# Moving the expert-output stores to the slot table from the sync engine's queue to the scalar engine's queue, with new landing bookkeeping

A Trainium2 kernel in raw Bass, reviewed for correctness before it was run.

## The reference

~~~python
import numpy as np
import jax
import jax.numpy as jnp
def _softmax(x, axis=-1):
    return jax.nn.softmax(x, axis=axis)
def _gelu(x):
    return jax.nn.gelu(x, approximate=True)
def _silu(x):
    return jax.nn.silu(x)
def _sigmoid(x):
    return jax.nn.sigmoid(x)
def _layernorm(x, axis=-1, eps=1e-05):
    m = jnp.mean(x, axis=axis, keepdims=True)
    v = jnp.var(x, axis=axis, keepdims=True)
    return (x - m) / jnp.sqrt(v + eps)
def _scatter_add(tgt, idx, src, axis=0):
    return tgt.at[idx].add(src)
def _segment_sum(src, seg, n):
    return jax.ops.segment_sum(src, seg, n)
kernel_name = 'mk_macaron_d1_jaxref_r8_19df3a'
def setup_inputs(seed: int=0):
    np.random.seed(seed)
    _w = jnp.asarray
    def _L0_attn_setup():
        import jax, jax.numpy as jnp
        import numpy as np
        EMBED = 256
        HEADS = 16
        HEAD_DIM = EMBED // HEADS
        CHUNK = 128
        BASE = 10000.0
        EPS = 1e-06
        def _alibi_log_decay(h):
            slopes = 2.0 ** (-8.0 * (jnp.arange(h, dtype=jnp.float32) + 1.0) / h)
            return -slopes
        def _lrpe_rotate(x):
            b, n, h, d = x.shape
            half = d // 2
            theta = BASE ** (-2.0 * jnp.arange(half, dtype=jnp.float32) / d)
            ang = jnp.arange(n, dtype=jnp.float32)[:, None] * theta[None, :]
            cos = jnp.cos(ang)[None, :, None, :]
            sin = jnp.sin(ang)[None, :, None, :]
            x1, x2 = (x[..., :half], x[..., half:])
            return jnp.concatenate([x1 * cos - x2 * sin, x1 * sin + x2 * cos], axis=-1)
        def _lightning_attn(q, k, v, log_lam):
            b, n, h, d = q.shape
            C = CHUNK
            nc = n // C
            qc = q.reshape(b, nc, C, h, d).transpose(1, 0, 2, 3, 4)
            kc = k.reshape(b, nc, C, h, d).transpose(1, 0, 2, 3, 4)
            vc = v.reshape(b, nc, C, h, d).transpose(1, 0, 2, 3, 4)
            i = jnp.arange(C, dtype=jnp.float32)
            diff = i[:, None] - i[None, :]
            D = jnp.where(diff[None] >= 0, jnp.exp(log_lam[:, None, None] * diff[None]), 0.0)
            decay_q = jnp.exp(log_lam[None, :] * (i[:, None] + 1.0))
            decay_k = jnp.exp(log_lam[None, :] * (C - 1.0 - i[:, None]))
            lam_C = jnp.exp(log_lam * C)
            def step(S, qkv):
                qi, ki, vi = qkv
                scores = jnp.einsum('bthd,bshd->bhts', qi, ki) * D[None]
                o_intra = jnp.einsum('bhts,bshd->bthd', scores, vi)
                o_inter = jnp.einsum('bthd,bhde->bthe', qi * decay_q[None, :, :, None], S)
                S_new = lam_C[None, :, None, None] * S + jnp.einsum('bshd,bshe->bhde', ki * decay_k[None, :, :, None], vi)
                return (S_new, o_intra + o_inter)
            S0 = jnp.zeros((b, h, d, d), q.dtype)
            _, o = jax.lax.scan(step, S0, (qc, kc, vc))
            return o.transpose(1, 0, 2, 3, 4).reshape(b, n, h, d)
        def _gated_group_rmsnorm(o, gate, weight):
            b, n, d = o.shape
            x = o * jax.nn.sigmoid(gate)
            xg = x.reshape(b, n, HEADS, HEAD_DIM)
            ms = jnp.mean(xg * xg, axis=-1, keepdims=True)
            xg = xg * jax.lax.rsqrt(ms + EPS)
            return xg.reshape(b, n, d) * weight
        key = jax.random.key(seed)
        ks = jax.random.split(key, 8)
        b, n, d = (2, 256, EMBED)
        std = 0.02
        return {'x': jax.random.normal(ks[0], (b, n, d), jnp.float32), 'Wq': jax.random.normal(ks[1], (d, d), jnp.float32) * std, 'Wk': jax.random.normal(ks[2], (d, d), jnp.float32) * std, 'Wv': jax.random.normal(ks[3], (d, d), jnp.float32) * std, 'Wo': jax.random.normal(ks[4], (d, d), jnp.float32) * std, 'Wg1': jax.random.normal(ks[5], (d, HEAD_DIM), jnp.float32) * std, 'Wg2': jax.random.normal(ks[6], (HEAD_DIM, d), jnp.float32) * std, 'norm_weight': jnp.ones((d,), jnp.float32)}
    _L0_attn_in = _L0_attn_setup()
    def _L0_ffn_setup():
        import jax, jax.numpy as jnp
        import numpy as np
        N_GROUP = 8
        TOPK_GROUP = 3
        TOP_K = 6
        ROUTED_SCALE = 1.0
        key = jax.random.key(seed)
        ks = jax.random.split(key, 8)
        B, S, H, I, E = (2, 256, 256, 128, 32)
        SI = 2 * I
        s = 0.02
        return {'hidden_states': jax.random.normal(ks[0], (B, S, H), jnp.float32), 'gate_weight': jax.random.normal(ks[1], (E, H), jnp.float32) * s, 'w1': jax.random.normal(ks[2], (E, I, H), jnp.float32) * s, 'w2': jax.random.normal(ks[3], (E, H, I), jnp.float32) * s, 'w3': jax.random.normal(ks[4], (E, I, H), jnp.float32) * s, 'sw1': jax.random.normal(ks[5], (SI, H), jnp.float32) * s, 'sw2': jax.random.normal(ks[6], (H, SI), jnp.float32) * s, 'sw3': jax.random.normal(ks[7], (SI, H), jnp.float32) * s}
    _L0_ffn_in = _L0_ffn_setup()
    _d = {'L0_attn_x': _L0_attn_in['x'], 'L0_attn_Wq': _L0_attn_in['Wq'], 'L0_attn_Wk': _L0_attn_in['Wk'], 'L0_attn_Wv': _L0_attn_in['Wv'], 'L0_attn_Wo': _L0_attn_in['Wo'], 'L0_attn_Wg1': _L0_attn_in['Wg1'], 'L0_attn_Wg2': _L0_attn_in['Wg2'], 'L0_attn_norm_weight': _L0_attn_in['norm_weight'], 'L0_ffn_gate_weight': _L0_ffn_in['gate_weight'], 'L0_ffn_w1': _L0_ffn_in['w1'], 'L0_ffn_w2': _L0_ffn_in['w2'], 'L0_ffn_w3': _L0_ffn_in['w3'], 'L0_ffn_sw1': _L0_ffn_in['sw1'], 'L0_ffn_sw2': _L0_ffn_in['sw2'], 'L0_ffn_sw3': _L0_ffn_in['sw3']}
    _x0 = _d['L0_attn_x']
    _d['L0_attn_x'] = jax.random.normal(jax.random.fold_in(jax.random.key(seed), 1), (2, 1024, 256), dtype=_x0.dtype)
    del _x0
    return _d
def reference(L0_attn_x, L0_attn_Wq, L0_attn_Wk, L0_attn_Wv, L0_attn_Wo, L0_attn_Wg1, L0_attn_Wg2, L0_attn_norm_weight, L0_ffn_gate_weight, L0_ffn_w1, L0_ffn_w2, L0_ffn_w3, L0_ffn_sw1, L0_ffn_sw2, L0_ffn_sw3):
    def _L0_attn_ref(x, Wq, Wk, Wv, Wo, Wg1, Wg2, norm_weight):
        import jax, jax.numpy as jnp
        import numpy as np
        EMBED = 256
        HEADS = 16
        HEAD_DIM = EMBED // HEADS
        CHUNK = 128
        BASE = 10000.0
        EPS = 1e-06
        def _alibi_log_decay(h):
            slopes = 2.0 ** (-8.0 * (jnp.arange(h, dtype=jnp.float32) + 1.0) / h)
            return -slopes
        def _lrpe_rotate(x):
            b, n, h, d = x.shape
            half = d // 2
            theta = BASE ** (-2.0 * jnp.arange(half, dtype=jnp.float32) / d)
            ang = jnp.arange(n, dtype=jnp.float32)[:, None] * theta[None, :]
            cos = jnp.cos(ang)[None, :, None, :]
            sin = jnp.sin(ang)[None, :, None, :]
            x1, x2 = (x[..., :half], x[..., half:])
            return jnp.concatenate([x1 * cos - x2 * sin, x1 * sin + x2 * cos], axis=-1)
        def _lightning_attn(q, k, v, log_lam):
            b, n, h, d = q.shape
            C = CHUNK
            nc = n // C
            qc = q.reshape(b, nc, C, h, d).transpose(1, 0, 2, 3, 4)
            kc = k.reshape(b, nc, C, h, d).transpose(1, 0, 2, 3, 4)
            vc = v.reshape(b, nc, C, h, d).transpose(1, 0, 2, 3, 4)
            i = jnp.arange(C, dtype=jnp.float32)
            diff = i[:, None] - i[None, :]
            D = jnp.where(diff[None] >= 0, jnp.exp(log_lam[:, None, None] * diff[None]), 0.0)
            decay_q = jnp.exp(log_lam[None, :] * (i[:, None] + 1.0))
            decay_k = jnp.exp(log_lam[None, :] * (C - 1.0 - i[:, None]))
            lam_C = jnp.exp(log_lam * C)
            def step(S, qkv):
                qi, ki, vi = qkv
                scores = jnp.einsum('bthd,bshd->bhts', qi, ki) * D[None]
                o_intra = jnp.einsum('bhts,bshd->bthd', scores, vi)
                o_inter = jnp.einsum('bthd,bhde->bthe', qi * decay_q[None, :, :, None], S)
                S_new = lam_C[None, :, None, None] * S + jnp.einsum('bshd,bshe->bhde', ki * decay_k[None, :, :, None], vi)
                return (S_new, o_intra + o_inter)
            S0 = jnp.zeros((b, h, d, d), q.dtype)
            _, o = jax.lax.scan(step, S0, (qc, kc, vc))
            return o.transpose(1, 0, 2, 3, 4).reshape(b, n, h, d)
        def _gated_group_rmsnorm(o, gate, weight):
            b, n, d = o.shape
            x = o * jax.nn.sigmoid(gate)
            xg = x.reshape(b, n, HEADS, HEAD_DIM)
            ms = jnp.mean(xg * xg, axis=-1, keepdims=True)
            xg = xg * jax.lax.rsqrt(ms + EPS)
            return xg.reshape(b, n, d) * weight
        b, n, d = x.shape
        q = (x @ Wq).reshape(b, n, HEADS, HEAD_DIM)
        k = (x @ Wk).reshape(b, n, HEADS, HEAD_DIM)
        v = (x @ Wv).reshape(b, n, HEADS, HEAD_DIM)
        q = jax.nn.silu(q)
        k = jax.nn.silu(k)
        q = _lrpe_rotate(q)
        k = _lrpe_rotate(k)
        log_lam = _alibi_log_decay(HEADS)
        o = _lightning_attn(q, k, v, log_lam).reshape(b, n, d)
        gate = x @ Wg1 @ Wg2
        o = _gated_group_rmsnorm(o, gate, norm_weight)
        return o @ Wo
    def _L0_ffn_ref(hidden_states, gate_weight, w1, w2, w3, sw1, sw2, sw3):
        import jax, jax.numpy as jnp
        import numpy as np
        N_GROUP = 8
        TOPK_GROUP = 3
        TOP_K = 6
        ROUTED_SCALE = 1.0
        B, S, H = hidden_states.shape
        x = hidden_states.reshape(-1, H)
        T = x.shape[0]
        E = gate_weight.shape[0]
        logits = x.astype(jnp.float32) @ gate_weight.astype(jnp.float32).T
        scores = jax.nn.softmax(logits, axis=-1)
        per_group = E // N_GROUP
        group_scores = scores.reshape(T, N_GROUP, per_group).max(axis=-1)
        _, group_idx = jax.lax.top_k(group_scores, TOPK_GROUP)
        group_mask = jax.nn.one_hot(group_idx, N_GROUP, dtype=scores.dtype).sum(axis=1)
        score_mask = jnp.repeat(group_mask, per_group, axis=1)
        tmp_scores = jnp.where(score_mask > 0, scores, 0.0)
        topk_weight, topk_idx = jax.lax.top_k(tmp_scores, TOP_K)
        topk_weight = topk_weight / (topk_weight.sum(axis=-1, keepdims=True) + 1e-20)
        topk_weight = topk_weight * ROUTED_SCALE
        combine = jnp.zeros((T, E), scores.dtype).at[jnp.arange(T)[:, None], topk_idx].add(topk_weight)
        def body(acc, ws):
            ew1, ew2, ew3, ce = ws
            h = jax.nn.silu(x @ ew1.T) * (x @ ew3.T)
            return (acc + ce[:, None] * (h @ ew2.T), None)
        y, _ = jax.lax.scan(body, jnp.zeros_like(x), (w1, w2, w3, combine.T))
        shared = jax.nn.silu(x @ sw1.T) * (x @ sw3.T) @ sw2.T
        return (y + shared).reshape(B, S, H)
    x = L0_attn_x
    x = x + 0.5 * _L0_ffn_ref(_layernorm(x, axis=-1), L0_ffn_gate_weight, L0_ffn_w1, L0_ffn_w2, L0_ffn_w3, L0_ffn_sw1, L0_ffn_sw2, L0_ffn_sw3)
    x = x + _L0_attn_ref(_layernorm(x, axis=-1), L0_attn_Wq, L0_attn_Wk, L0_attn_Wv, L0_attn_Wo, L0_attn_Wg1, L0_attn_Wg2, L0_attn_norm_weight)
    x = x + 0.5 * _L0_ffn_ref(_layernorm(x, axis=-1), L0_ffn_gate_weight, L0_ffn_w1, L0_ffn_w2, L0_ffn_w3, L0_ffn_sw1, L0_ffn_sw2, L0_ffn_sw3)
    return x
_drawn_inputs = setup_inputs
def setup_inputs(seed=0):
    import zlib
    import numpy as np
    out = dict(_drawn_inputs(seed))
    spreads = {'L0_attn_norm_weight': (1.0, 0.2)}
    factors = {'L0_attn_Wg1': 8.0,
     'L0_attn_Wg2': 8.0,
     'L0_ffn_gate_weight': 8.0,
     'L0_ffn_w1': 8.0,
     'L0_ffn_w2': 8.0,
     'L0_ffn_w3': 8.0,
     'L0_ffn_sw1': 3.466,
     'L0_ffn_sw2': 3.456,
     'L0_ffn_sw3': 3.446}
    for name, (base, spread) in spreads.items():
        noise = np.random.default_rng([zlib.crc32(name.encode()), seed]).standard_normal(out[name].shape)
        drawn = base * np.exp(spread * noise) if base else spread * noise
        out[name] = jnp.asarray(drawn.astype(out[name].dtype))
    for name, factor in factors.items():
        out[name] = (out[name] * factor).astype(out[name].dtype)
    return out
~~~

## The kernel before

This version passed the check below.

Parts that the change does not touch are left out, as marked.

~~~python
import itertools
import numpy as np
import concourse.bass as bass
from concourse import mybir
from contextlib import ExitStack
F32 = mybir.dt.float32
F16 = mybir.dt.float16
I32 = mybir.dt.int32
ALU = mybir.AluOpType
ACT = mybir.ActivationFunctionType
AX = mybir.AxisListType
P = 128
B, N, H = 2, 1024, 256
T = B * N
NT = T // P
KC = H // P
E, I = 32, 128
NG, TOPG, TOPK = 8, 3, 6
EG = E // NG
SI = 256
HEADS, HD = 16, 16
HC = P // HD
CH = N // P
ST = (T * TOPK + E * (P - 1)) // P
ST += ST % 2
NQ = ST // 2
NB = T * TOPK // P
NP = NB // 2
RR = 36
SPAN = (RR + 1) * P
LN_EPS, RMS_EPS = 1e-5, 1e-6
WE = KC * 2 * I
WG = EG * WE
RX = 8
EDGE = 8
AHEAD = 4
FILLS, FILL = 6, 8
EARLY = 2
GONE = 6
REST = TOPK - EARLY
ADDS = REST + EARLY - 1
RY = 2
RA = 2 * RY
KEEP = 28
RO = 4
PADG, PADE = 2 * NG - TOPG, E + 8 - TOPK
TB, KS = 512, SI // P
QKV = 3 * H
SLOT = 48
SPARE = 32
RB = 2
NOW, LATE = (0, 2), (1, 3)
# ... lines 53 to 60 left out
CONST, CONST_W = constant_layout()
OWN, OWN_W = CONST["odd"][0], CONST_W - CONST["odd"][0]
def begun(value):
    return not isinstance(value, int) or value > 0
def last_of(value, most):
    return min(value, most) if isinstance(value, int) else value
def hold(eng, sem, value, held):
    eng.wait_ge(sem, value)
    eng.sem_inc(held, 1)
class Chain:
    def __init__(self, eng, sem):
# ... lines 72 to 83 left out
def program(nc, x_in, w13_in, w2_in, gate_in, sw13_in, sw2_in, wqkv_in, wg1_in, wg2_in, wo_in, nw_in,
            const_in, turn_in, out, table, y_table, columns_table):
    ctx = ExitStack()
    with ctx:
        def sb(name, shape, dt=F32):
            return ctx.enter_context(nc.sbuf_tensor(name, shape, dt))
        def sem(name):
            return ctx.enter_context(nc.semaphore(name))
        bank = [ctx.enter_context(nc.psum_tensor(f"bank{i}", [P, 512], F32)) for i in range(8)]
# ... lines 93 to 101 left out
        s_c, s_big, s_shared = sem("s_c"), sem("s_big"), sem("s_shared")
        s_held, s_half, s_fill = sem("s_held"), sem("s_half"), sem("s_fill")
        s_again = [sem(f"s_again{n}") for n in range(T // TB)]
        s_rows, s_yst = [sem(f"s_rows{u}") for u in range(RX)], [sem(f"s_yst{u}") for u in range(RY)]
        e_xp, e_in, e_xt, e_h, e_s, e_g, e_gp, e_gt, e_yp, e_y = (
            sem(f"e_{n}") for n in ("xp", "in", "xt", "h", "s", "g", "gp", "gt", "yp", "y"))
        ch, chp = Chain(nc.vector, sem("s_ch")), Chain(nc.gpsimd, sem("s_chp"))
# ... lines 109 to 121 left out
        N_BIG = NG + NG // 2
# ... lines 123 to 134 left out
        def ffn(f):
            with ExitStack() as mem:
                combine, share = (mem.enter_context(nc.sbuf_tensor(f"{n}_{f}", [P, NT * TOPK], dt))
                                  for n, dt in (("combine", I32), ("share", F32)))
                ring, sw13, sw2 = (mem.enter_context(nc.sbuf_tensor(f"{n}_{f}", [P, width], F32)) for n, width in (
                    ("ring", KC * SPAN), ("sw13", KC * 2 * SI), ("sw2", KS * H)))
                if f == 0:
# ... lines 142 to 145 left out
                    back_ok = [ctx.enter_context(nc.semaphore(f"a_back{b}")) for b in range(RB)]
                    def gather_rows(j, b):
                        for k in range(REST):
                            col = (j // B + b * CH) * TOPK + k
                            nc.gpsimd.indirect_dma_start(
                                out=back[j % RB][:, k * H:(k + 1) * H], out_offset=None, in_=y_table,
                                in_offset=bass.IndirectOffsetOnAxis(ap=combine[:, col:col + 1], axis=0)
                            ).then_inc(back_ok[j % RB], 16)
                    all_there, shared = moe(f, combine, share, ring, area, sw13, sw2)
                    attention(share, back, back_ok, gather_rows, all_there, shared, area, sw13, sw2, staged, ring)
                else:
                    moe(f, combine, share, ring, None, sw13, sw2)
        def moe(f, combine, share, ring, area, sw13, sw2):
            with ExitStack() as mem:
                def sb(name, shape, dt=F32):
                    return mem.enter_context(nc.sbuf_tensor(f"{name}_{f}", shape, dt))
                def sem(name):
                    return ctx.enter_context(nc.semaphore(f"{name}_{f}"))
# ... lines 164 to 172 left out
                at = list(itertools.accumulate([0, P, 2 * P, P, E, E, E, E, E, E, 6 * NT, NT * 8, W6, W6,
                                                P // 2, P // 2, W6 // 2, W6 // 2]))
                ones, own, most, start, end, few, count, first_row, pad, st, top_slot, *others = (
                    mids[:, a:b] for a, b in itertools.pairwise(at))
                inti, intj = (a.bitcast(I32) for a in others[:2])
# ... lines 178 to 182 left out
                else:
                    y = [sb(f"ey{u}", [P, 4 * H]) for u in range(RY)]
                    products = GONE * WE
                    s1, *gTs = [w13[:, products + n * KS * TB:products + (n + 1) * KS * TB] for n in range(3)]
                    spare = (NB % RR + 1) * P
                    again = [ring[:, a:a + KC * TB] for a in (spare, spare + KC * TB, SPAN + spare, 0)]
                    returned = [back[:, i * H:(i + 1) * H] for i in range(KEEP)] + spared
                slots, which = sb("slots", [P, NB], I32), sb("which", [P, 2 * ST], I32)
                last_of_column = sb("lastcol", [P, 1], I32)
                top = sb("top", [P, NT * 8])
# ... lines 193 to 195 left out
                red, red2 = sb("red", [P, NT]), sb("red2", [P, NT])
                low, first_token, lap = sb("low", [P, NG - TOPG]), sb("first_token", [P, 1]), sb("lap", [P, 2])
                msk16 = back[:, NT * H + 3 * E16:NT * H + 3 * E16 + E16 // 2].bitcast(F16) if f else sb("msk16", [P, E16], F16)
                parts, taken = [], 0
# ... lines 200 to 216 left out
                s_last = [sem(f"s_last{q}") for q in range(4)] if f else []
                s_there, s_add = sem("s_there"), sem("s_add")
                s_out, s_here = (sem("s_out"), None) if f else (None, sem("s_here"))
                bT, bPos, bL, bIdx = bank[0:2], bank[1], bank[2], bank[3]
                bS, bYs = (bank[0:4], bank[4:8]) if f else (bank[4:8], (bank[0], bank[2], bank[6], bank[7]))
                its = range(T // TB) if f else NOW
                bX, bH, bG, bY = bank[0:2], bank[2:4], bank[4:6], bank[6:8]
                done, read = f * NQ, f * NP
                def v3(ap, k):
                    return ap.rearrange("p (t k) -> p t k", k=k)
# ... lines 227 to 232 left out
                with nc.Block() as block:
                    @block.sync
                    def _(sp):
                        if f == 0:
                            load_small(sp)
                        sp.dma_start(sw13[:, :], sw13_in).then_inc(s_shared, 16)
                        sp.dma_start(sw2[:, :], sw2_in).then_inc(s_shared, 16)
                        tables = table.rearrange("(q t p) h -> q p t h", q=4, p=P)
                        for q in range(4):
                            sp.wait_ge(s_xn, (q + 1) * NT // 4)
                            sp.dma_start(tables[q], xn[:, q * NT // 4 * H:(q + 1) * NT // 4 * H].rearrange(
                                "p (t h) -> p t h", h=H)).then_inc(s_st, 16)
                        if f == 1:
                            sp.wait_ge(s_xt, NT)
                            sp.dma_start(columns_table, xnT[:, :]).then_inc(s_st, 16)
                        if f == 0:
                            sp.wait_ge(s_xt, NT)
                            sp.dma_start(
                                columns_table[:, 0:KC * len(LATE) * TB].rearrange("p (k i t) -> p k i t", k=KC, t=TB),
                                xnT[:, :].rearrange("p (k i t) -> p k i t", k=KC, t=TB)[:, :, LATE[0]::2, :]).then_inc(s_st, 16)
                            load_experts(sp)
                            sp.wait_ge(s_big, N_BIG * 16)
                        def store(it, u):
                            m = it * RY + u
                            sp.wait_ge(e_y, done + m * 2 + 2)
                            sp.dma_start(y_table.rearrange("(p t) h -> p t h", t=ST)[:, bass.ds(m * 4, 4), :],
                                         y[u].rearrange("p (t h) -> p t h", h=H)).then_inc(s_yst[u], 16)
                            if f == 1 or u > 0:
                                sp.wait_ge(s_yst[(u - 1) % RY], (it + f * (NQ // 2 // RY) + (u > 0)) * 16)
                            else:
                                sp.wait_ge(s_yst[(u - 1) % RY], it * 16)
                            sp.sem_inc(s_there, 4)
                        turns = NQ // 2 // RY - 2
                        if f == 0:
                            with sp.Fori(0, FILLS) as it:
                                sp.dma_start(
                                    y_table.rearrange("(p t) h -> p t h", t=ST)[:, bass.ds(it * FILL + ST - FILLS * FILL, FILL), :],
                                    w13[:, 0:FILL * H].rearrange("p (t h) -> p t h", h=H)).then_inc(s_fill, 16)
                                for u in range(RY):
                                    store(it, u)
                            sp.wait_ge(s_fill, FILLS * 16)
                        with sp.Fori(0 if f else FILLS, turns) as it:
                            for u in range(RY):
                                store(it, u)
                        sp.wait_ge(e_h, done + NQ - EDGE)
                        if f == 0:
                            sp.dma_start(area[:, 0:KC * len(LATE) * TB], columns_table[:, 0:KC * len(LATE) * TB]
                                         ).then_inc(s_here, 16)
                        else:
                            stored = columns_table.rearrange("p (k i t) -> p i k t", k=KC, t=TB)
                            for it in range(T // TB):
                                sp.dma_start(again[it].rearrange("p (k t) -> p k t", k=KC), stored[:, it]).then_inc(s_again[it], 16)
                        for it in range(turns, turns + 2):
                            for u in range(RY):
                                store(it, u)
                        for u in range(RY):
                            sp.wait_ge(s_yst[u], (f + 1) * (NQ // 2 // RY) * 16)
                        sp.sem_inc(s_there, 4)
                        if f == 1:
                            outs = out.rearrange("(q t p) h -> q p t h", q=4, p=P)
                            w = NT * H // 4
                            for q in range(4):
                                sp.wait_ge(s_add, (TOPK - 1) * NT + (q + 1) * NT // 4)
                                sp.dma_start(outs[q], x[:, q * w:(q + 1) * w].rearrange("p (t h) -> p t h", h=H)
                                             ).then_inc(s_out, 16)
                            sp.wait_ge(s_out, 4 * 16)
                    @block.gpsimd
                    def _(pool):
                        if f == 0:
                            nc.gpsimd.memset(half[:, :], -0.5).then_inc(s_half, 1)
                            chp(nc.gpsimd.memset(eps_ln[:, :], LN_EPS))
                        def sentinels():
                            for k in range(NG - TOPG):
                                value = -3.1e38 - 5e36 * k
                                nc.gpsimd.memset(low[:, k:k + 1], value)
                                last = nc.gpsimd.memset(v3(group, PADG)[:, :, NG + k:NG + k + 1], value)
                                if k < PADE - E:
                                    last = nc.gpsimd.memset(v3(val, PADE)[:, :, E + k:E + k + 1], value)
                            nc.gpsimd.memset(ones[:, :], 1.0)
# ... lines 312 to 315 left out
                        for k in range(NT // 2):
                            pool.wait_ge(s_var, 2 * k + 2)
                            inverse_root(chp, rs[:, 2 * k:2 * k + 2], v3(mv[:, :], 2)[:, 2 * k:2 * k + 2, 1], s_rstd)
                            if f == 1 and k == 1:
                                sentinels()
                        pool.wait_ge(s_st, 80)
                        pool.wait_ge(s_slots, 1)
                        for q in range(NP):
                            if f == 0 and AHEAD <= q < EDGE + RX + AHEAD:
                                pool.wait_ge(e_xp, q - AHEAD - max(0, q - EDGE - AHEAD) // EDGE + 1)
                            elif AHEAD <= q < EDGE + AHEAD:
                                pool.wait_ge(e_xp, read + q - AHEAD + 1)
                            elif q >= RX:
                                pool.wait_ge(e_xp, read + q - RX + 1)
                            for a in range(2):
                                t = 2 * q + a
                                pool.indirect_dma_start(
                                    out=rows[q % RX][:, a * H:(a + 1) * H], out_offset=None, in_=table,
                                    in_offset=bass.IndirectOffsetOnAxis(ap=slots[:, t:t + 1], axis=0)
                                ).then_inc(s_rows[q % RX], 16)
                        def stored(k):
                            end = pool.value_load(last_of_column[k:k + 1, 0:1], min_val=1, max_val=ST)
                            hold(pool, s_there, end + 4, s_held)
                        pool.wait_ge(s_known, 2)
                        pool.wait_ge(e_xp, read + NP)
                        for n in range(columns):
                            k = TOPK - 1 - n
                            stored(k)
                            for i in range(NT):
                                g = n * NT + i
                                if g == (KEEP if f else NT):
                                    pool.wait_ge(e_h, done + GONE * NT // 2)
                                    pool.wait_ge(e_yp, done + GONE * NT // 2)
                                if g >= len(returned):
                                    pool.wait_ge(s_add, g - len(returned) + 1)
                                pool.indirect_dma_start(
                                    out=returned[g % len(returned)], out_offset=None, in_=y_table,
                                    in_offset=bass.IndirectOffsetOnAxis(
                                        ap=combine[:, i * TOPK + k:i * TOPK + k + 1], axis=0)
                                ).then_inc(s_back[n] if n < TOPK - 1 else s_last[i // 4], 16)
                    @block.scalar
                    def _(act):
                        if f == 0:
                            act.wait_ge(s_half, 1)
# ... lines 360 to 378 left out
                        def numbered(i):
                            act.wait_ge(s_oh, i + 1)
                            nc.scalar.activation(oh[i % RO], oh[i % RO], ACT.Copy, scale=c("number", i, i + 1)).then_inc(s_ohs, 1)
                        if f == 0:
                            silu(0)
                        exponentials()
                        for i in range(NT):
                            numbered(i)
                            if f == 0 and i == 2:
                                silu(1)
                        def gate(q, u):
                            act.wait_ge(e_h, done + q + 1)
                            if begun(q - 1):
                                act.wait_ge(e_g, done + q - 1)
                            nc.scalar.activation(two(es[u % 2][:, :]), part(u, 0), ACT.Silu).then_inc(e_s, 1)
                        def output(q, u, lap):
                            act.wait_ge(e_yp, done + q + 1)
                            stored = (f * (NQ // RA) + lap) * 16
                            if u % 2 == 0 and begun(stored):
                                act.wait_ge(s_yst[u // 2], stored)
                            nc.scalar.copy(y[u // 2][:, u % 2 * 2 * H:(u % 2 + 1) * 2 * H], bY[u % 2][:, :]).then_inc(e_y, 1)
                        def columns_of(t, n):
                            _, values = nc.values_load_multi_w_load_instructions(
                                which[0:1, bass.ds(t + ST, n)], engines=[mybir.EngineType.Activation], min_val=0,
                                max_val=RR * P - 1, skip_runtime_bounds_check_because="within the ring")
                            return list(values)
                        def tile_columns(q, u, column):
                            act.wait_ge(e_in, done + q + 1)
                            if begun(q - 1):
                                act.wait_ge(e_h, done + q - 1)
                            for a in range(2):
                                last = nc.scalar.copy(xt[u % 2][:, a * H:(a + 1) * H].rearrange("p (k i) -> p k i", k=KC),
                                                      blocks[:, :, bass.ds(column[a], P)])
                            last.then_inc(e_xt, 1)
                        def pairs(q0, lap, n=RA, first=False, more=True):
                            column = columns_of(q0 * 2 + 2, 2 * n if more else 2 * n - 2)
                            for i in range(n):
                                if i < n - 1 or more:
                                    tile_columns(q0 + i + 1, i + 1, column[2 * i:2 * i + 2])
                                gate(q0 + i, i)
                                if i > 1 or not first:
                                    output(q0 + i - 2, (i - 2) % RA, lap - (i < 2))
                        act.wait_ge(s_known, 1)
                        tile_columns(0, 0, columns_of(0, 2))
                        pairs(0, 0, first=True)
                        with act.Fori(0, NQ // RA - 2) as it:
                            pairs(it * RA + RA, it + 1)
                        pairs(NQ - RA, NQ // RA - 1, more=False)
                        for u in range(2):
                            output(NQ - 2 + u, RA - 2 + u, NQ // RA - 1)
                        if f == 1:
                            for it in range(T // TB):
                                silu(it)
                    @block.vector
                    def _(dve):
                        def stats(i):
                            if f == 0 and i % 4 == 0:
                                dve.wait_ge(s_x[i // 4], 16)
                            ch(nc.vector.bn_stats(st[:, 6 * i:6 * i + 6], x[:, i * H:(i + 1) * H]))
                            dve.sem_inc(s_held, 1)
                            nc.vector.bn_aggr(mv[:, 2 * i:2 * i + 2], st[:, 6 * i:6 * i + 6]).then_inc(s_var, 1)
                        def norm(i):
# ... lines 441 to 493 left out
                        ch(nc.vector.scalar_tensor_tensor(first_row[:, :], first_row[:, :], 1.0, count[:, :], ALU.add, ALU.subtract))
                        ch(nc.vector.tensor_tensor_scan(end[:, :], ones[:, 0:E], inti[:, 0:E], 0.0, ALU.mult, ALU.add))
                        ch(nc.vector.scalar_tensor_tensor(start[:, :], end[:, :], 1.0, inti[:, 0:E], ALU.add, ALU.subtract))
                        ch(nc.vector.tensor_tensor(pad[:, :], start[:, :], first_row[:, :], ALU.subtract))
                        ch(nc.vector.tensor_tensor(count[:, :], inti[:, 0:E], count[:, :], ALU.subtract))
                        ch(nc.vector.tensor_scalar(few[:, :], end[:, :], first_token[:, :], None, ALU.is_le))
                        ch(nc.vector.tensor_reduce(red[:, 0:1], few[:, :], AX.X, ALU.add))
                        ch(nc.vector.tensor_scalar(red[:, 0:1], red[:, 0:1], float(E - 1), None, ALU.min))
# ... lines 502 to 537 left out
                        for n in range(1, NB // RR + 1):
                            ch(nc.vector.tensor_scalar(lap[:, n - 1:n], tile_start, float(n * RR * P), float(RR * P),
                                                       ALU.is_ge, ALU.mult))
                        for n in range(1, NB // RR + 1):
                            ch(nc.vector.tensor_tensor(tile_start, tile_start, lap[:, n - 1:n], ALU.subtract))
                        nc.vector.tensor_scalar(own[:, P:2 * P], ident, tile_start, None, ALU.mult).then_inc(s_own, 1)
                        dve.wait_ge(s_idx, NT)
                        nc.vector.tensor_scalar(slots[:, :], bIdx[:, 0:NB], -1.0, None, ALU.add).then_inc(s_slots, 1)
                        dve.wait_ge(s_which, 1)
                        nc.vector.tensor_copy(which[:, :], bPos[:, 0:2 * ST]).then_inc(s_known, 1)
                        dve.wait_ge(s_e, 1)
                        ch(nc.vector.scalar_tensor_tensor(v3(equal[:, :], E), v3(place[:, :], E), 0.0,
# ... lines 550 to 556 left out
                        digits(top_slot[:, :])
                        nc.vector.scalar_tensor_tensor(combine[:, :], lo16[:, :], float(ST), hi16[:, :], ALU.mult, ALU.add)
                        dve.wait_ge(s_which, 2)
                        ch(nc.vector.tensor_reduce(red[:, 0:1], bIdx[:, 0:P], AX.X, ALU.max))
# ... lines 561 to 572 left out
                        def copy_in(q, u, at):
                            dve.wait_ge(e_xp, read + q + 1)
                            if begun(q - 1):
                                dve.wait_ge(e_xt, done + q - 1)
                            new = bX[u % 2][:, :].rearrange("p (a k i) -> p k a i", a=2, k=KC)
                            last = nc.vector.tensor_copy(
                                blocks[:, :, bass.ds(at, 2 * P)].rearrange("p k (a i) -> p k a i", a=2), new)
                            if isinstance(q, int) and q and q % (RR // 2) == 0:
                                last = nc.vector.tensor_copy(blocks[:, :, RR * P:SPAN], new[:, :, 0])
                            last.then_inc(e_in, 1)
                        def multiply(q, u):
                            dve.wait_ge(e_s, done + q + 1)
                            if begun(q - 1):
                                dve.wait_ge(e_gp, done + q - 1)
                            nc.vector.tensor_tensor(two(eg[u % 2][:, :]), two(es[u % 2][:, :]), part(u, 1), ALU.mult
                                                    ).then_inc(e_g, 1)
                        def copy_mid(q, u):
                            dve.wait_ge(e_gp, done + q + 1)
                            if begun(q - 1):
                                dve.wait_ge(e_yp, done + q - 1)
                            nc.vector.tensor_copy(egT[u % 2][:, :], bG[u % 2][:, 0:2 * P]).then_inc(e_gt, 1)
                        def weights():
# ... lines 595 to 620 left out
                        def pairs(q0, n, at=None, first=False):
                            for i in range(n):
# ... lines 623 to 629 left out
                                elif isinstance(q, int) and q + 2 < NP:
                                    copy_in(q + 2, i, (q + 2) % (RR // 2) * 2 * P)
                                elif not isinstance(q, int) or q + 2 < NQ:
                                    hold(dve, e_in, done + q + 2, e_in)
                                multiply(q, i)
# ... lines 635 to 674 left out
                    def _(pe):
# ... lines 676 to 757 left out
                        pe.wait_ge(s_own, 1)
                        nc.tensor.matmul(bPos[:, 0:2 * ST], ones[:, 0:P], own[:, 0:2 * ST], start=True, stop=True).then_inc(s_which, 1)
                        pe.wait_ge(s_slots, 1)
                        pe.wait_ge(s_own, 2)
# ... lines 762 to 766 left out
                        def experts_of(t, n):
                            _, values = nc.values_load_multi_w_load_instructions(
                                which[0:1, bass.ds(t, n)], engines=[mybir.EngineType.PE], min_val=0, max_val=E - 1,
                                skip_runtime_bounds_check_because="at most the last expert")
                            return list(values)
                        def transpose_in(q, u, lap):
                            pe.wait_ge(s_rows[u], (f * (NP // RX) + lap + 1) * 32)
                            if begun(q - 1):
                                pe.wait_ge(e_in, done + q - 1)
                            for a in range(2):
                                for k in range(KC):
# ... lines 778 to 780 left out
                        def up(q, u, expert):
                            pe.wait_ge(e_xt, done + q + 1)
                            if begun(q - 1):
                                pe.wait_ge(e_g, done + q - 1)
                            for a in range(2):
                                for k in range(KC):
                                    last = nc.tensor.matmul(
                                        bH[u % 2][:, a * 2 * I:(a + 1) * 2 * I],
                                        xt[u % 2][:, a * H + k * P:a * H + (k + 1) * P],
                                        w13[:, bass.ds(expert[a] * WE + k * 2 * I, 2 * I)],
                                        start=(k == 0), stop=(k == KC - 1))
                            last.then_inc(e_h, 1)
                        def transpose_mid(q, u):
                            pe.wait_ge(e_g, done + q + 1)
                            if begun(q - 1):
                                pe.wait_ge(e_gt, done + q - 1)
                            for a in range(2):
                                last = nc.tensor.transpose(bG[u % 2][:, a * P:(a + 1) * P], eg[u % 2][:, a * I:(a + 1) * I], ident)
                            last.then_inc(e_gp, 1)
                        def down(q, u, expert):
                            pe.wait_ge(e_gt, done + q + 1)
                            if begun(q - 1):
                                pe.wait_ge(e_y, done + q - 1)
                            for a in range(2):
                                last = nc.tensor.matmul(bY[u % 2][:, a * H:(a + 1) * H], egT[u % 2][:, a * I:(a + 1) * I],
                                                        w2[:, bass.ds(expert[a] * H, H)], start=True, stop=True)
                            last.then_inc(e_yp, 1)
                        def pairs(q0, lap, n=RX, more=True, first=False):
                            known = {} if first else {i - 4: v for i, v in enumerate(experts_of(q0 * 2 - 4, 4))}
                            for i in range(n):
                                q = q0 + i
                                if more and not (isinstance(q, int) and q + 2 >= NP):
                                    transpose_in(q + 2, (i + 2) % RX, lap + (i + 2) // RX)
                                if i % 4 == 0:
                                    known.update((2 * i + a, v) for a, v in enumerate(experts_of(q * 2, 8)))
                                if first and i == 1:
                                    pe.wait_ge(s_known, 2)
                                up(q, i, [known[2 * i], known[2 * i + 1]])
                                if i or not first:
                                    transpose_mid(q - 1, i + 1)
                                if first and i == 2 and f == 0:
                                    pe.wait_ge(s_yc, 2 * len(its))
                                if i > 1 or not first:
                                    down(q - 2, i, [known[2 * i - 4], known[2 * i - 3]])
                            return known
# ... lines 826 to 832 left out
                        pairs(NP - RX, NP // RX - 1)
                        with pe.Fori(0, (NQ - NP) // 4) as it:
                            pairs(it * 4 + NP, 0, n=4, more=False)
                        known = experts_of(NQ * 2 - 4, 4)
                        transpose_mid(NQ - 1, NQ - 1)
                        down(NQ - 2, NQ - 2, known[0:2])
                        down(NQ - 1, NQ - 1, known[2:4])
                        if f == 0:
                            pe.wait_ge(s_here, 16)
                            pe.wait_ge(e_in, NP)
                            late_products(area, sw13, 0, 0).then_inc(s_h, 1)
                        if f == 1:
                            shared_in(0)
                            pe.wait_ge(e_y, done + NQ)
                            for it in range(1, T // TB):
                                shared_in(it)
# ... lines 849 to 851 left out
                            results(7)
                return s_there, (s_h, s_si, s_g, s_y, s_yc)
        def attention(share, back, back_ok, gather_rows, all_there, shared, area, sw13, sw2, staged, ring):
            with ExitStack() as mem:
                def sb(name, shape, dt=F32):
                    return mem.enter_context(nc.sbuf_tensor(f"{name}_a", shape, dt))
                def pair(name, width, rows=P):
                    return [sb(f"{name}{b}", [rows, width]) for b in range(B)]
                def sem(name):
                    return ctx.enter_context(nc.semaphore(f"a_{name}"))
# ... lines 862 to 906 left out
                STEPS = range(1, NT + 2)
# ... lines 908 to 911 left out
                with nc.Block() as block:
# ... lines 913 to 938 left out
                    def _(pool):
                        def swapped(j, b):
                            n = j // B
                            pool.wait_ge(silu_ok, j + 1)
                            pool.wait_ge(turn_ok[n % 2], (n // 2 + 1) * 16)
                            if j:
                                pool.wait_ge(rot_ok, j)
                            swap_half(nc.gpsimd, n, 0).then_inc(swap_ok, 1)
                        def roots(j):
                            if not -4 <= j < NT:
                                return
                            at = roots_of(j)
                            pool.wait_ge(var_ok, last_of(j + 5, NT))
                            if j >= 0:
                                pool.wait_ge(eps_ok, j + 1)
                            if j > 1:
                                pool.wait_ge(wide_ok, j - 1)
                            if j > -3:
                                pool.wait_ge(xn_ok, last_of(j + 3, NT))
                                pool.wait_ge(shift_ok, last_of(j + 3, NT))
                            nc.gpsimd.tensor_tensor(root[j % 2][:, at], power[j % 2][:, at],
                                                    half[:, 0:1].broadcast_to([P, at.stop - at.start]), ALU.pow
                                                    ).then_inc(root_ok, 1)
                        pool.wait_ge(all_there, ST + 4)
                        for j in range(RB):
                            gather_rows(j, j % B)
                        for j in range(RB - 5, NT + 2):
                            roots(j - 1)
                            if j + 5 < NT:
                                pool.wait_ge(add_ok, (j + 5 - RB + 1) * ADDS)
                                gather_rows(j + 5, (j + 5) % B)
                            if j > -2:
                                at(swapped, j + 2)
                    @block.tensor
                    def _(pe):
                        def late_in(n, half):
                            if n:
                                pe.wait_ge(late_g if half else late_si, H0 + n)
                            late_products(area, sw13, n, half).then_inc(late_h, 1)
                        def late_results(v):
                            pe.wait_ge(late_g, H0 + v // 2 + 1)
                            for i in (2 * v % 4, 2 * v % 4 + 1):
                                for k in range(KS):
                                    last = nc.tensor.matmul(bLateY[v][:, i % 2 * H:(i % 2 + 1) * H],
                                                            late_gT[v // 2][:, k * TB + i * P:k * TB + (i + 1) * P],
# ... lines 984 to 1424 left out
def constants():
# ... lines 1426 to 1429 left out
    values = {
        "ident": np.eye(P), "before": (p[:, None] < p[None, :]), "iota": np.tile(p, (P, 1)),
# ... lines 1432 to 1458 left out
def kernel(**inputs):
# ... lines 1460 to 1482 left out
    args = [nc.dram_tensor("in_" + k, v.shape, F32, kind="ExternalInput").ap() for k, v in arrays.items()]
    args.append(nc.dram_tensor("out_x", (T, H), F32, kind="ExternalOutput").ap())
    args.append(nc.dram_tensor("token_table", (T, H), F32, kind="Internal").ap())
    args.append(nc.dram_tensor("slot_table", (ST * P, H), F32, kind="Internal").ap())
    args.append(nc.dram_tensor("token_columns", (P, KC * T), F32, kind="Internal").ap())
# ... lines 1488 to 1491 left out
~~~

## The change

The scalar engine copies the down-projection results from PSUM into `y`, so it now also starts the DMA of each finished four-tile buffer into `y_table`. This removes the hop through the sync engine. The sync engine only waits for each store to land and publishes it in `s_there`. The count therefore equals the number of tiles landed, and the readers wait for `end` and `ST` without the former lag of four.

~~~diff
--- before.py
+++ after.py
@@ -251,30 +251,23 @@
                                 columns_table[:, 0:KC * len(LATE) * TB].rearrange("p (k i t) -> p k i t", k=KC, t=TB),
                                 xnT[:, :].rearrange("p (k i t) -> p k i t", k=KC, t=TB)[:, :, LATE[0]::2, :]).then_inc(s_st, 16)
                             load_experts(sp)
                             sp.wait_ge(s_big, N_BIG * 16)
-                        def store(it, u):
-                            m = it * RY + u
-                            sp.wait_ge(e_y, done + m * 2 + 2)
-                            sp.dma_start(y_table.rearrange("(p t) h -> p t h", t=ST)[:, bass.ds(m * 4, 4), :],
-                                         y[u].rearrange("p (t h) -> p t h", h=H)).then_inc(s_yst[u], 16)
-                            if f == 1 or u > 0:
-                                sp.wait_ge(s_yst[(u - 1) % RY], (it + f * (NQ // 2 // RY) + (u > 0)) * 16)
-                            else:
-                                sp.wait_ge(s_yst[(u - 1) % RY], it * 16)
+                        def landed(it, u):
+                            sp.wait_ge(s_yst[u], (it + f * (NQ // 2 // RY) + 1) * 16)
                             sp.sem_inc(s_there, 4)
                         turns = NQ // 2 // RY - 2
                         if f == 0:
                             with sp.Fori(0, FILLS) as it:
                                 sp.dma_start(
                                     y_table.rearrange("(p t) h -> p t h", t=ST)[:, bass.ds(it * FILL + ST - FILLS * FILL, FILL), :],
                                     w13[:, 0:FILL * H].rearrange("p (t h) -> p t h", h=H)).then_inc(s_fill, 16)
                                 for u in range(RY):
-                                    store(it, u)
+                                    landed(it, u)
                             sp.wait_ge(s_fill, FILLS * 16)
                         with sp.Fori(0 if f else FILLS, turns) as it:
                             for u in range(RY):
-                                store(it, u)
+                                landed(it, u)
                         sp.wait_ge(e_h, done + NQ - EDGE)
                         if f == 0:
                             sp.dma_start(area[:, 0:KC * len(LATE) * TB], columns_table[:, 0:KC * len(LATE) * TB]
                                          ).then_inc(s_here, 16)
@@ -283,12 +276,9 @@
                             for it in range(T // TB):
                                 sp.dma_start(again[it].rearrange("p (k t) -> p k t", k=KC), stored[:, it]).then_inc(s_again[it], 16)
                         for it in range(turns, turns + 2):
                             for u in range(RY):
-                                store(it, u)
-                        for u in range(RY):
-                            sp.wait_ge(s_yst[u], (f + 1) * (NQ // 2 // RY) * 16)
-                        sp.sem_inc(s_there, 4)
+                                landed(it, u)
                         if f == 1:
                             outs = out.rearrange("(q t p) h -> q p t h", q=4, p=P)
                             w = NT * H // 4
                             for q in range(4):
@@ -334,9 +324,9 @@
                                     in_offset=bass.IndirectOffsetOnAxis(ap=slots[:, t:t + 1], axis=0)
                                 ).then_inc(s_rows[q % RX], 16)
                         def stored(k):
                             end = pool.value_load(last_of_column[k:k + 1, 0:1], min_val=1, max_val=ST)
-                            hold(pool, s_there, end + 4, s_held)
+                            hold(pool, s_there, end, s_held)
                         pool.wait_ge(s_known, 2)
                         pool.wait_ge(e_xp, read + NP)
                         for n in range(columns):
                             k = TOPK - 1 - n
@@ -396,8 +386,12 @@
                             stored = (f * (NQ // RA) + lap) * 16
                             if u % 2 == 0 and begun(stored):
                                 act.wait_ge(s_yst[u // 2], stored)
                             nc.scalar.copy(y[u // 2][:, u % 2 * 2 * H:(u % 2 + 1) * 2 * H], bY[u % 2][:, :]).then_inc(e_y, 1)
+                            if u % 2:
+                                act.wait_ge(e_y, done + q + 1)
+                                act.dma_start(y_table.rearrange("(p t) h -> p t h", t=ST)[:, bass.ds((lap * RY + u // 2) * 4, 4), :],
+                                              y[u // 2].rearrange("p (t h) -> p t h", h=H)).then_inc(s_yst[u // 2], 16)
                         def columns_of(t, n):
                             _, values = nc.values_load_multi_w_load_instructions(
                                 which[0:1, bass.ds(t + ST, n)], engines=[mybir.EngineType.Activation], min_val=0,
                                 max_val=RR * P - 1, skip_runtime_bounds_check_because="within the ring")
@@ -958,9 +952,9 @@
                                 pool.wait_ge(shift_ok, last_of(j + 3, NT))
                             nc.gpsimd.tensor_tensor(root[j % 2][:, at], power[j % 2][:, at],
                                                     half[:, 0:1].broadcast_to([P, at.stop - at.start]), ALU.pow
                                                     ).then_inc(root_ok, 1)
-                        pool.wait_ge(all_there, ST + 4)
+                        pool.wait_ge(all_there, ST)
                         for j in range(RB):
                             gather_rows(j, j % B)
                         for j in range(RB - 5, NT + 2):
                             roots(j - 1)
~~~

## The check

The check is the build for the chip, then a run in the instruction-level simulator with its race detector on. The run must end, and the outputs must be finite and agree with the reference within bounds. The ways it can end:

A. it passes
B. a data race: two accesses to the same memory (SBUF, PSUM or DRAM) that nothing orders, a PSUM bank conflict among them
C. a semaphore race: a wait that different increments can meet, or an increment or clear that is not ordered with a wait and can change what the wait sees
D. deadlock or hang: instructions wait on each other for ever, whether the build finds the cycle, the simulator stops, or the run times out
E. NaN or inf turns up in an output or on the way
F. wrong values: finite, but they differ from the reference by more than the check allows
G. a read of memory that was never written or still holds another tile's data, or an access out of bounds
H. the build refuses the kernel: no space, an operand or instruction that the hardware rules do not allow, or a check of the builder such as low-precision accumulation
I. the chip stops the program with an error

## The review, before the run

Sizes: ST = 128 tiles, NQ = 64 pairs, NP = 48, RY = 2, RA = 4. There are 32 stores of four tiles for each `f`, sixteen on each `s_yst[u]`. `turns` = 14, and the fill covers tiles 80 to 127 in six DMAs of eight tiles.

**Store index.** `output(1, 1, 0)` stores m = 0, tiles 0 to 3. In the loop at `it` = 0, i = 1 gives `output(3, 3, 0)` with m = 1, and i = 3 gives `output(5, 1, 1)` with m = 2. The tail `output(63, 3, 15)` gives m = 31, tiles 124 to 127. Every tile is stored once. Safe.

**`y` buffers.** The DMA follows `act.wait_ge(e_y, done + q + 1)`. `e_y` rises by one per copy on one in-order engine, so both halves are written. Reuse is held by `act.wait_ge(s_yst[u // 2], stored)` on even u, and `stored` counts every earlier store of that buffer. For f = 1, lap 0 it is 256, the total from f = 0. Safe.

**`s_yst`.** Only one store per semaphore is in flight, because the next one is behind that ACT wait. `landed` waits for `(it + 16f + 1) * 16`, which the store of lap `it` completes. Safe.

**`s_there`.** For f = 0 the loops run 6, 8 and 2 turns with two increments of four each, giving 128. For f = 1 they run 14 and 2 turns, again 128. The value 4(m+1) now means tiles below 4(m+1) have landed. The old code meant tiles below 4m, so replacing `end + 4` by `end` and `ST + 4` by `ST` is exact. `end` is at most ST, so no wait is unreachable.

**Deadlock.** ACT needs nothing from SP inside the pair loop. SP waits for ACT's DMAs, its own DMAs and `e_h`. No cycle is visible.

**Gathers against stores.** Pool waits on `s_there`, behind SP's wait on `s_yst`, so the gathered rows have landed. In attention all 32 stores have landed. Between f = 0 and f = 1 the blocks separate the readers from the new writers.

**`y_table`, the fill against the stores.** This place deserves the least trust. In f = 0, SP still writes tiles `it * FILL + ST - FILLS * FILL` from `w13`, counting completions in `s_fill`. The stores m = 20 to 31 write those same tiles 80 to 127.

Before, SP issued both. Its program passed `sp.wait_ge(s_fill, FILLS * 16)` after m = 11, so every overlapping store came after all fills had landed. Now that wait holds only SP, and the stores leave from ACT.

Before store 20 (q = 40, 41) ACT waits for `e_yp`, `e_h`, `e_in`, `s_yst` and its own `e_y`. None of these carries `s_fill`. After the fills SP signals only `s_there`, and late in the block the `s_here` load. `s_there` is waited on by Pool in `stored(k)`, after `pool.wait_ge(e_xp, read + NP)`.

That needs `transpose_in(47)`, which PE issues at q = 45. `down(41)`, which gates `output(41)`, is issued at q = 43. So even a path from Pool through DVE back to ACT starts too late to order store 20.

The last fill is issued after m = 9 has landed, so by timing it probably finishes well before m = 20 and the values would be right. But nothing orders the two writes. They sit on different queues, and the Trainium skill's DMA page says that only a wait on the completion semaphore orders dependent DMAs. A race detector that follows DRAM should report a write-after-write. ACT needs a wait on `s_fill` before lap 10.

**Build.** ACT now computes a dynamic DRAM offset while holding eight loaded column values. Register pressure is a small doubt. The DMA is a plain fp32 copy, and ACT's queue may issue it.

**Numerics.** No arithmetic changed.

Chances: A 16%, B 73%, C 2%, D 2%, E 1%, F 1%, G 1%, H 3%, I 1%.

Forecast: B

## The result

The version failed with a data race.

~~~text
RaceCondition: Single-core race (core 0)
WRITE(slot_table) without proper synchronization with prior op WRITE(slot_table) that updates s_fill to 16, but this WRITE only waited on s_fill >= 0. Both are SDMA packets (numbered per (queue, engine) ring, over the whole run, in the order their producers registered them): prior is packets on HWDGE queue of SP (qSPDynamicHW) engines 0,1,2,3,4,5,6,7,8,9,10,11,12,13,14,15 (#25 on engine 0); current is packets on HWDGE queue of Activation (qActDynamicHW) engines 0,1,2,3,4,5,6,7,8,9,10,11,12,13,14,15 (#20 on engine 0): different DMA queues, and nothing but a waited semaphore orders packets acros [cut]
Prior Instruction I-96 :  SP DMACopy out=[dt.float32@slot_table_set:R[SP_tmp_94][[32768, 128], [1, 2048]], R64[SP_bcreg1_lo:SP_bcreg1_hi]] in=[dt.float32@w13_set:[[16384, 128], [1, 2048]], R64[SP_bcreg1_lo:SP_bcreg1_hi]] queue=qSPDynamicHW mode=Copy oob_is_err=True cce_op=AluOpType.bypass single_packet=False ant_dge_precooked=True  update:S[s_fill]+=16
Current Instruction I-962 : ACT DMACopy out=[dt.float32@slot_table_set:R[Activation_tmp_960][[32768, 128], [1, 1024]], R64[Activation_bcreg1_lo:Activation_bcreg1_hi]] in=[dt.float32@gT0_0_set:[[1024, 128], [1, 1024]], R64[Activation_bcreg1_lo:Activation_bcreg1_hi]] queue=qActDynamicHW mode=Copy oob_is_err=True cce_op=AluOpType.bypass single_packet=False ant_dge_precooked=True  update:S[s_yst0]+=16
~~~

## The repair

A later version passed the same check. Against the failing version:

~~~diff
--- before.py
+++ after.py
@@ -409,20 +409,24 @@
                             for i in range(n):
                                 if i < n - 1 or more:
                                     tile_columns(q0 + i + 1, i + 1, column[2 * i:2 * i + 2])
                                 gate(q0 + i, i)
                                 if i > 1 or not first:
                                     output(q0 + i - 2, (i - 2) % RA, lap - (i < 2))
                         act.wait_ge(s_known, 1)
                         tile_columns(0, 0, columns_of(0, 2))
                         pairs(0, 0, first=True)
-                        with act.Fori(0, NQ // RA - 2) as it:
-                            pairs(it * RA + RA, it + 1)
+                        if f == 0:
+                            with act.Fori(1, FILLS + 2) as it:
+                                pairs(it * RA, it)
+                            act.wait_ge(s_fill, FILLS * 16)
+                        with act.Fori(1 if f else FILLS + 2, NQ // RA - 1) as it:
+                            pairs(it * RA, it)
                         pairs(NQ - RA, NQ // RA - 1, more=False)
                         for u in range(2):
                             output(NQ - 2 + u, RA - 2 + u, NQ // RA - 1)
                         if f == 1:
                             for it in range(T // TB):
                                 silu(it)
                     @block.vector
                     def _(dve):
                         def stats(i):
~~~

## Why

The fault is a lost order between two sets of writes to `y_table` in the `f == 0` block. ST is 128, so the six fills that SP issues in `with sp.Fori(0, FILLS) as it:` start at tile 80 + 8 * `it` and cover tiles 80 to 127. The stores cover four tiles each, from tile 4m for m = 0 to 31, so m = 20 to 31 write the same tiles as the fills.

Before the change one engine issued both. SP's fill loop issued stores m = 0 to 11, and then SP stood at `sp.wait_ge(s_fill, FILLS * 16)`. Every overlapping store left SP after that wait, so all fills had landed. The line was written on SP and said nothing about another engine, but it ordered all fills before those stores.

The change moved the store into `output` as `act.dma_start(y_table...)` and left the wait on SP. There it now holds back `landed` and, later, the load into `area`, neither of which writes `y_table`. ACT's own waits in the pair loop are on `e_y`, `e_yp`, `e_h`, `e_g`, `e_in` and `s_yst`, and none of these carries a fill's completion. `s_there`, which SP raises after the wait, is read by Pool only after `pool.wait_ge(e_xp, read + NP)`. That count needs `transpose_in(47)`, which PE issues later than the `down(41)` that store 20 needs.

The message fits this count. The prior write is SP's, reads `w13_set` and "updates s_fill to 16", so it is the first fill, tiles 80 to 87. The current write is on `qActDynamicHW` and updates `s_yst0`, so m is even. Among tiles 80 to 87 the only even m is 20. In the failing code that is `output(41, 1, 10)`, reached in `pairs(40, 10)` at i = 3, with start tile (10 * 2 + 0) * 4 = 80. "this WRITE only waited on s_fill >= 0" says that ACT had never waited on that semaphore.

The repair splits ACT's pair loop for `f == 0`. `with act.Fori(1, FILLS + 2) as it:` runs laps 1 to 7, whose last output is q = 29, that is m = 14, tiles 56 to 59. Then `act.wait_ge(s_fill, FILLS * 16)` waits for all 96 increments. The next store is m = 15, tiles 60 to 63, so every store from tile 80 on comes after every fill.

This cures the fault: the store waits for the completion count of the transfers it overwrites. It cannot deadlock with SP. The last fill leaves SP once m = 9 has landed, and ACT has issued stores up to m = 14 before it waits.

Writing the loop as `pairs(it * RA, it)` from 1 in place of `pairs(it * RA + RA, it + 1)` from 0 only renumbers the laps. For `f == 1`, which has no fills, the trips are the same as before. The diff changes nothing else, so the new `landed` count and the waits reduced to `end` and `ST` stood in the version that passed.

The evidence does not settle whether any tile came out with fill data, since the run stopped at the race. It also does not show why the fill is needed.

## On a chip

The fault could do harm: the skill's page on DMA states that DMAs are ordered only by a wait on a completion semaphore, so a late fill could replace expert outputs in tiles 80 to 127 with weight data. By the code's timing this looks unlikely, because even the last fill is issued once m = 9 has landed, eleven stores before m = 20. No chip run is shown.

## The review in hindsight

The review was right. What decided it was looking at a wait that the change left untouched and asking what it still held: "Now that wait holds only SP, and the stores leave from ACT."

It then listed ACT's waits before store 20, found none that carries `s_fill`, and closed the one indirect path, through Pool and `e_xp`, by counting PE's order. It named m = 20 with q = 40 and 41, which is the store the message leads to, and its remedy, a wait on `s_fill` before lap 10, is what the repair does two laps earlier. It also kept apart what timing makes probable and what a semaphore orders. Its list of ACT's waits left out `e_g`, which `gate` also waits on; that count carries no fill either, so the conclusion stands.

## What to carry to other kernels

When a DMA moves from one engine's queue to another, list every wait that stood before it on the old engine, including those for other transfers to the same DRAM. Each of them ordered the moved DMA through the old engine's program order, and any that the moved DMA still needs must be repeated on the new engine or carried there by a semaphore that engine waits on. Compare the address ranges of all writers of a table, fills and initialisation included, as well as its writers and readers. That a transfer started long before does not order it: between different DMA queues, only a waited semaphore does.
